# A change to a kernel

A Trainium2 kernel in raw Bass. Each change is traced through the code before it is run; then its result is given, and at the end why.

## The inputs

From the reference program:

~~~python
kernel_name = 'mk_gnn_ffn_d2_gnn_r32_024f51'
~~~

The reference program's inputs, by name, type and shape:

~~~text
x: float32 [3125, 256]
src: int32 [50000]
dst: int32 [50000]
edge_attr_32: float32 [50000, 32]
L0_gnn_We0: float32 [32, 64]
L0_gnn_be0: float32 [64]
L0_gnn_We1: float32 [32, 64]
L0_gnn_be1: float32 [64]
L0_gnn_Wo0: float32 [256]
L0_gnn_bo0: float32 []
L0_gnn_Wo1: float32 [256]
L0_gnn_bo1: float32 []
L0_gnn_Wg0: float32 [256, 256]
L0_gnn_as0: float32 [4, 64]
L0_gnn_ad0: float32 [4, 64]
L0_gnn_Wge0: float32 [64, 256]
L0_gnn_ae0: float32 [4, 64]
L0_gnn_bg0: float32 [256]
L0_gnn_Wg1: float32 [256, 256]
L0_gnn_as1: float32 [1, 256]
L0_gnn_ad1: float32 [1, 256]
L0_gnn_Wge1: float32 [64, 256]
L0_gnn_ae1: float32 [1, 256]
L0_gnn_bg1: float32 [256]
L0_ffn_gate_w: float32 [256, 8]
L0_ffn_gate_b: float32 [8]
L0_ffn_w1: float32 [8, 256, 1024]
L0_ffn_b1: float32 [8, 1024]
L0_ffn_w2: float32 [8, 1024, 256]
L0_ffn_b2: float32 [8, 256]
L1_gnn_lin_w: float32 [1, 256]
L1_gnn_lin_b: float32 [1]
L1_ffn_W_fx: float32 [256, 512]
L1_ffn_b_fx: float32 [512]
L1_ffn_W_x: float32 [256, 512]
L1_ffn_b_x: float32 [512]
L1_ffn_W_slice: float32 [64, 64]
L1_ffn_b_slice: float32 [64]
L1_ffn_W_q: float32 [64, 64]
L1_ffn_W_k: float32 [64, 64]
L1_ffn_W_v: float32 [64, 64]
L1_ffn_W_out: float32 [512, 256]
L1_ffn_b_out: float32 [256]
L1_ffn_temperature: float32 [1, 8, 1, 1]
~~~

## The kernel

This version passes the check below. Parts that the changes do not touch are left out, as marked.

~~~python
from contextlib import ExitStack
import concourse.bass as bass
from concourse import mybir
P = 128
N, E, D = 3125, 50000, 256
NB = -(-N // P)
NP = NB * P
ET = -(-(-(-E // P)) // 14) * 14
RING = 140
PAIRS = ET // 2
QUADS, HELD = ET // 4, RING // 4
FLIGHT = 8
# ... lines 13 to 30 left out
def after(count):
    return count + 1
# ... lines 33 to 100 left out
def graph_tables(nc, g, io):
    with ExitStack() as ctx:
# ... lines 103 to 115 left out
        loaded, linked, hot, used = s.sem("loaded"), s.sem("linked"), s.sem("hot"), s.sem("used")
# ... lines 117 to 127 left out
        with s.block() as block:
# ... lines 129 to 140 left out
            def _(dve):
# ... lines 142 to 151 left out
                nc.vector.memset(zero16[:, 0:1], 0.0).then_inc(used, 1)
# ... lines 153 to 159 left out
                def group(n, half):
                    dve.wait_ge(used, after(n))
# ... lines 162 to 211 left out
            def _(pe):
# ... lines 213 to 215 left out
                def group(n, half):
# ... lines 217 to 220 left out
                    mm.then_inc(used, 1)
# ... lines 222 to 273 left out
def lagged(eng, step, ahead=1):
    def both(b, i, j):
        following = (b + 2, i, j + 1) if ahead == 2 else (b + 1, 1 - i, j + i)
        step((b, i, j), following if not isinstance(b, int) or b + ahead < NB else None)
# ... lines 278 to 283 left out
def project_nodes(nc, g, io, layer, x_in, normalise):
    H = HEADS[layer]
    F = D // H
    W = D + 2 * H + 1
    with ExitStack() as ctx:
        s = Space(nc, ctx, f"prj{layer}")
# ... lines 290 to 309 left out
        nm = lambda n: io[f"L0_gnn_{n}{layer}"]
# ... lines 311 to 499 left out
class Gather:
    AHEAD = ((60, 70, 70, 70), (34, 42, 46, 58))
    def __init__(self, nc, ctx, g, layer):
        s = Space(nc, ctx, f"gat{layer}")
        self.g, self.sent = g, 0
        self.upto = self.AHEAD[layer]
# ... lines 506 to 526 left out
def lookup(nc, g, layer):
    H = HEADS[layer]
    V = H + 1
    WIDE = V * NB
    GRP = (4, 7)[layer]
# ... lines 532 to 536 left out
    with ExitStack() as ctx:
        s = Space(nc, ctx, f"look{layer}")
# ... lines 539 to 632 left out
def counts(nc, g, io):
    with ExitStack() as ctx:
# ... lines 635 to 650 left out
        hot, used = ([s.sem(f"{n}{k}") for k in range(2)] for n in ("hot", "used"))
        summed, read, stored = ([s.sem(f"{n}{i}") for i in range(2)] for n in ("summed", "read", "stored"))
# ... lines 653 to 655 left out
        with s.block() as block:
# ... lines 657 to 670 left out
            def _(dve):
# ... lines 672 to 685 left out
                def visit(p, w, then=None):
                    for k in range(2):
                        dve.wait_ge(used[k], after(p + w))
# ... lines 689 to 704 left out
            def _(act):
# ... lines 706 to 708 left out
                def visit(p, w):
                    slot = (p + w) % 2
                    act.wait_ge(used[0], after(p + w))
# ... lines 712 to 736 left out
            def _(pe):
                edges["tensor"](pe)
                for k in range(2):
                    pe.sem_inc(used[k], 1)
                pe.wait_ge(ready, after(1))
                first = 0
                for w in range(NW):
# ... lines 744 to 749 left out
                    with pe.Fori(first, last + 1) as p:
                        for k in range(2):
# ... lines 752 to 758 left out
                            mm.then_inc(used[k], 1)
# ... lines 760 to 764 left out
def edge_weights(nc, g, io, layer):
    H = HEADS[layer]
    first_head = sum(HEADS[:layer])
    chunks = [(c, min(P, ET - c)) for c in range(0, ET, P)]
    with ExitStack() as ctx:
        s = Space(nc, ctx, f"wts{layer}")
# ... lines 771 to 773 left out
        before, here, tail = dsts[:, 0:ET], dsts[:, ET:], dsts[:, :].bitcast(F32)
# ... lines 775 to 931 left out
def aggregate(nc, g, io, layer, out_dram):
    H = HEADS[layer]
# ... lines 934 to 936 left out
    with ExitStack() as ctx:
        s = Space(nc, ctx, f"agg{layer}")
# ... lines 939 to 941 left out
        msg = None if layer else s.sb("msg", [P, 2, 4 * R])
        residuals = [g.x_norm] if layer == 0 else [g.x_mid, g.x_norm, io["x"]]
        own = [s.sb(f"own{i}", [P, ROW]) for i in range(SLOTS3)]
        res = [s.sb(f"res{i}", [P, len(residuals), D]) for i in range(SLOTS3)]
        looped, y, inv = ([s.sb(f"{n}{i}", [P, w]) for i in range(2)] for n, w in (("looped", R), ("y", D), ("inv", H)))
        bias, zero = s.sb("bias", [P, D]), s.sb("zero", [P, P])
        apart, far = s.sb("apart", [P, 2, P]), s.sem("far")
        acc = [s.ps(f"acc{i}") for i in range(2)]
        summed, read, finished, consts, linked, zeroed, self_made, turned_up = (
            s.sem(n) for n in ("summed", "read", "finished", "consts", "linked", "zeroed", "self_made", "turned_up"))
        ready, used, stored = ([s.sem(f"{n}{k}") for k in range(2)] for n in ("ready", "used", "stored"))
        loaded = [s.sem(f"loaded{i}") for i in range(SLOTS3)]
        n_loads = 1 + len(residuals)
        heads = lambda t: t.rearrange("p (h f) -> p h f", h=H)
        row_of = lambda b: slice(b * P, (b + 1) * P)
        def last_quad(eng, b):
            return eng.value_load(g.tile_quads[0:1, b + 1:b + 2], min_val=0, max_val=QUADS - 1)
        with s.block() as block:
            @block.gpsimd
            def _(pool):
                g.gather.on_gpsimd(pool, PAIRS)
            @block.sync
            def _(sp):
                g.gather.on_sync(sp)
            @block.scalar
            def _(act):
                act.dma_start(bias[:, :], across(io[f"L0_gnn_bg{layer}"], D)).then_inc(consts, 16)
                def load(b):
                    i = b % SLOTS3
                    act.dma_start(own[i][:, :], g.hx_rows[row_of(b), :]).then_inc(loaded[i], 16)
                    for n, src in enumerate(residuals):
                        act.dma_start(res[i][:, n, :], src[row_of(b), :]).then_inc(loaded[i], 16)
                def make_self(b):
                    act.wait_ge(loaded[b % SLOTS3], after(16 * n_loads * (b // SLOTS3 + 1)))
                    if b >= 2:
                        act.wait_ge(summed, after(b - 1))
                    for h in range(H):
                        cols = slice(h * (F + 1), (h + 1) * (F + 1))
                        act.activation(looped[b % 2][:, cols], own[b % SLOTS3][:, cols], ACT.Copy,
                                       scale=g.w_self[:, b, h:h + 1]).then_inc(self_made, 1)
                def store(b):
                    act.wait_ge(finished, after(b + 1))
                    if not layer:
                        act.activation(y[b % 2][:, :], y[b % 2][:, :], ACT.Relu).then_inc(turned_up, 1)
                        act.wait_ge(turned_up, after(b + 1))
                    act.dma_start(out_dram[row_of(b), :], y[b % 2][:, :]).then_inc(stored[b % 2], 16)
                def visit(q, b):
                    act.wait_ge(ready[1], after(q + b))
                    for n in range(2):
                        away = act.activation(apart[:, n, :], g.nodes[:, row_of(b)], ACT.Abs,
                                              bias=at(g.dst_f, 4 * q + 2 + n), scale=-1.0)
                    away.then_inc(far, 1)
                    act.wait_ge(far, after(q + b + 1))
                    act.wait_ge(used[1], after(q + b))
                    act.activation(oh[1][:, :, :], apart[:, :, :], ACT.Relu, scale=-1.0,
                                   bias=g.ones[:, 0:1]).then_inc(ready[1], 1)
                load(0)
                first = 0
                for b in range(NB):
                    make_self(b)
                    if b >= 2:
                        store(b - 2)
                    if b + 1 < NB:
                        if b >= 2:
                            act.wait_ge(self_made, after(H * (b - 1)))
                        load(b + 1)
                    if not layer:
                        last = last_quad(act, b)
                        visit(first, b)
                        with act.If(last > first):
                            with act.Fori(first + 1, last + 1) as q:
                                visit(q, b)
                        first = last
                store(NB - 2)
                store(NB - 1)
                for i in range(2):
                    act.wait_ge(stored[i], after(16 * TURNS[i]))
            @block.vector
            def _(dve):
                dve.memset(zero[:, :], 0.0).then_inc(zeroed, 1)
                link = Linked(dve, linked)
                dve.wait_ge(consts, after(16))
# ... lines 1024 to 1030 stand in the diff
                            at(ring, q % HELD).rearrange("p (k f) -> p k f", f=F + 1),
                            g.w_cols[:, bass.ds(4 * q, 4), 0:H].rearrange("p k h -> p (k h)").unsqueeze(2)
                            .to_broadcast([P, 4 * H, F + 1]), ALU.mult)
                        if frees:
                            weighted.then_inc(freed, 1)
                    for k in range(2 if layer else 1):
                        dve.wait_ge(used[k], after(q + b))
                        if layer:
                            if frees and k == 1:
                                dve.sem_inc(freed, 1)
                            for n in range(2):
                                tile = 4 * q + 2 * k + n
                                hot = dve.tensor_scalar(oh[k][:, n, :], g.nodes[:, row_of(b)], at(g.dst_f, tile),
                                                        at(g.w_cols, tile)[:, 0:1], ALU.is_equal, ALU.mult)
                        else:
                            hot = dve.tensor_tensor(
                                oh[k][:, :, :], g.nodes[:, row_of(b)].unsqueeze(1).to_broadcast([P, 2, P]),
                                g.dst_f[:, bass.ds(4 * q + 2 * k, 2)].unsqueeze(2).to_broadcast([P, 2, P]), ALU.is_equal)
                        hot.then_inc(ready[k], 1)
                        if then and not k:
                            found = then()
                    return found
                def prepare(b):
                    i = b % SLOTS3
                    dve.wait_ge(loaded[i], after(16 * n_loads * (b // SLOTS3 + 1)))
                    base = res[i][:, 0, :]
                    link(dve.tensor_tensor(base, base, bias[:, :], ALU.add))
                    for n in range(1, len(residuals)):
                        link(dve.tensor_tensor(base, base, res[i][:, n, :], ALU.add))
                def finish(b):
                    i = b % 2
                    base = res[b % SLOTS3][:, 0, :]
                    sums = heads(acc[i][:, 0:R])
                    dve.wait_ge(summed, after(b + 1))
                    dve.wait_ge(stored[i], after(16 * (b // 2)))
                    link(dve.reciprocal(inv[i][:, :], sums[:, :, F]))
                    if layer:
                        dve.scalar_tensor_tensor(y[i][:, :], acc[i][:, 0:D], inv[i][:, 0:1], base, ALU.mult,
                                                 ALU.add).then_inc(finished, 1)
                        dve.wait_ge(finished, after(b + 1))
                        dve.sem_inc(read, 1)
                    else:
                        link(dve.tensor_tensor(heads(y[i][:, :]), sums[:, :, 0:F],
                                               inv[i][:, :].unsqueeze(2).to_broadcast([P, H, F]), ALU.mult))
                        dve.sem_inc(read, 1)
                        dve.tensor_tensor(y[i][:, :], y[i][:, :], base, ALU.add).then_inc(finished, 1)
                first = 0
                last = visit(first, 0, False, lambda: last_quad(dve, 0))
                for b in range(NB):
                    prepare(b)
                    with dve.If(last > first):
                        with dve.Fori(first + 1, last + 1) as q:
                            visit(q, b, True)
                    if b:
                        finish(b - 1)
                    if b + 1 < NB:
                        first, last = last, visit(last, b + 1, False, lambda: last_quad(dve, b + 1))
                finish(NB - 1)
            @block.tensor
            def _(pe):
                pe.wait_ge(zeroed, after(1))
                first = 0
                for b in range(NB):
                    sums = acc[b % 2][:, 0:R]
                    if b >= 2:
                        pe.wait_ge(read, after(b - 1))
                    pe.wait_ge(self_made, after(H * (b + 1)))
                    pe.matmul(sums, g.ident[:, :], looped[b % 2][:, :], start=True, stop=False, skip_group_check=True)
                    last = last_quad(pe, b)
                    with pe.Fori(first, last + 1) as q:
                        rows = at(ring, q % HELD) if layer else at(msg, (q + b) % 2)
                        for k in range(2):
                            pe.wait_ge(ready[k], after(q + b + 1))
                            for n in range(2):
                                t = (2 * k + n) * (ROW if layer else R)
                                mm = pe.matmul(sums, oh[k][:, n, :], rows[:, t:t + R], start=False, stop=False,
                                               skip_group_check=True)
                            mm.then_inc(used[k], 1)
                    pe.matmul(acc[b % 2][:, 0:1], zero[:, :], zero[:, 0:1], start=False, stop=True,
                              skip_group_check=True).then_inc(summed, 1)
                    first = last
# ... lines 1112 to 1133 left out
        logits, hot, number, work, before = (cube(n) for n in ("logits", "hot", "number", "work", "before"))
# ... lines 1135 to 1548 left out
        kept, saved, came, summed, read = ([s.sem(f"{n}{i}") for i in range(2)] for n in (
            "kept", "saved", "came", "summed", "read"))
# ... lines 1551 to 1963 left out
def main_program(nc, io, out):
    with ExitStack() as whole:
# ... lines 1966 to 1981 left out
        with ExitStack() as counted:
            with ExitStack() as graph:
# ... lines 1984 to 1994 left out
                for layer, target in enumerate((g.x_mid, g.x_gnn)):
                    if layer:
                        project_nodes(nc, g, io, layer, g.x_mid, False)
                    with ExitStack() as held:
                        words = ET * SW + 2 * NB * SW
                        room = held.enter_context(nc.sbuf_tensor(f"room{layer}", [P, words], F32))
                        g.per_edge = room[:, 0:ET * SW].rearrange("p (j c) -> p j c", c=SW)
                        g.spare = room[:, ET * SW:ET * SW + 2 * NB * SW].rearrange("p (n b c) -> p n b c", n=2, c=SW)
                        g.gather = Gather(nc, held, g, layer)
                        lookup(nc, g, layer)
                        g.w_cols = held.enter_context(nc.sbuf_tensor(f"w_cols{layer}", [P, ET, 4], F32))
                        g.nodes = held.enter_context(nc.sbuf_tensor(f"nodes{layer}", [P, NP], F32))
                        edge_weights(nc, g, io, layer)
                        aggregate(nc, g, io, layer, target)
# ... lines 2009 to 2049 left out
~~~

## The check

Each version is built for the chip and then run in the instruction-level simulator with its race detector on. The run must end, and the outputs must be finite and agree with the reference within bounds. A version can fail by a data race, a semaphore race, a deadlock, NaN or inf, wrong values, a read of memory that it has not written, or a refusal by the build. The simulator fills memory that was never written with NaN and refuses most reads of bytes that still belong to an earlier tile. The race detector takes semaphore waits and drains, with what follows from them, as order. Queue order serves between TensorE's matmuls and transposes, except in the row-tile case below; on another engine it does not order a compute instruction's write after an earlier compute instruction's read, whatever the distance. It also counts as data races, when nothing orders them, two engines on one PSUM bank and 32-partition quadrant, reads included; two matmuls from different row tiles of one tiling mode into one bank and quadrant; and two Pool instructions in which different Q7 cores both read or both write the same 16 partitions, the cores being counted from each operand's start partition. A wait on an engine's compute instruction covers its earlier compute instructions. Most reads of SBUF or PSUM bytes last written under another tensor's name are refused, padding included.

## Change 1, to the kernel above

~~~diff
--- before.py
+++ after.py
@@ -1024,7 +1024,7 @@
                 def visit(q, b, frees, then=None):
                     found = None
                     dve.wait_ge(in_order, after(q + 1))
-                    if not layer:
+                    if not layer and not (isinstance(q, int) and q + b == 0):
                         dve.wait_ge(used[1], after(q + b - 1))
                         weighted = dve.tensor_tensor(
                             at(msg, (q + b) % 2).rearrange("p (k f) -> p k f", f=F + 1),
~~~

### Trace

1. There is one hunk, in `visit` of the `block.vector` part of `aggregate`. The guard `if not layer:` becomes `if not layer and not (isinstance(q, int) and q + b == 0):`. It governs `dve.wait_ge(used[1], after(q + b - 1))`, the `weighted` multiply that writes `at(msg, (q + b) % 2)`, and the optional `weighted.then_inc(freed, 1)`. It touches `msg`, `used[1]` and `freed`, with reads of `ring` and `g.w_cols`. No shape or allocation changes.

2. Which calls are skipped? In layer 0, DVE starts with `first = 0` and `last = visit(first, 0, False, lambda: last_quad(dve, 0))`, so q is the Python integer 0 and b is 0: the new condition excludes this call. The loop calls `visit(q, b, True)` take the variable of `dve.Fori(first + 1, last + 1)`, a run-time value. The calls `visit(last, b + 1, False, ...)` pass the result of `value_load`, and b + 1 is at least 1, so q + b is not 0 there. Exactly one visit loses its body. In layer 1 `not layer` was already false, so nothing changes.

3. Is the lost wait needed? `after(count)` returns count + 1, so at q + b = 0 the wait was `used[1] >= after(-1)`, that is 0. It passes on any value, so its loss alone is harmless.

4. Does a semaphore count shift? `frees` is False in the skipped call, so `weighted.then_inc(freed, 1)` was never issued there. The rest of the visit runs: `dve.wait_ge(used[0], after(0))`, the `tensor_tensor` into `oh[0]` with `ALU.is_equal`, `hot.then_inc(ready[0], 1)`, then `then()` supplies `found`. `range(2 if layer else 1)` gives only k = 0 on DVE; `ready[1]` comes from ACT's `visit(first, b)`, once from the `far` side and once counted by the `oh[1]` write. ACT does not wait on `weighted`. All counts match the version before, so nothing new hangs.

5. One detail of step 4 is corrected: `away.then_inc(far, 1)` raises `far`, and only the `oh[1]` Relu raises `ready[1]`, so it is one increment per visit. The conclusion about counts stands.

6. Who reads slot 0 of `msg` for quad 0 of block 0? PE issues the `looped[0]` matmul with `start=True`, loads `last`, and enters `pe.Fori(first, last + 1)` at q = 0, b = 0. `rows = at(msg, (q + b) % 2)` is slot 0. It waits `ready[0] >= after(1)`, which DVE's `hot` still satisfies, then `pe.matmul(sums, oh[k][:, n, :], rows[:, t:t + R], ...)` reads columns 0 to R and R to 2R of slot 0; k = 1 reads the other two quarters after `ready[1]`. All 4R columns of slot 0 are therefore read.

7. Has anything written those bytes before? `msg` is created in this call by `s.sb("msg", [P, 2, 4 * R])`. Among the printed instructions of `aggregate`, GpSimd and SP run the gather, ACT writes `bias`, `own`, `res`, `looped`, `y`, `apart` and `oh[1]`, and DVE clears only `zero`. The only writer of `msg` is `weighted`. The gather fills `ring`, as the multiply's input `at(ring, q % HELD)` shows; its body is left out, but it is built by `Gather(nc, held, g, layer)` before `msg` exists, so it cannot hold that tensor.

8. Could a later visit fill slot 0 in time? The next writer of slot 0 is the visit with q + b = 2. It waits `used[1] >= after(1)`, which counts PE's finished first visit. The write is ordered after PE's q = 0 read, so it cannot come first. The middle trip is sound: q + b = 5 writes slot 1 under `used[1] >= after(4)`, and PE reads slot 1. The last quad of the last block follows the same rule. The waits leave no new race, since PE's read of slot 0 has simply no producer.

9. How does this surface? The bytes either were never written, hence NaN, or hold an earlier scope's tensor under another name, and reading those is refused. If the read went through on NaN, the zero entries of the one-hot would not mask it, and block 0's sums would turn NaN; but the read precedes any output. PSUM is not otherwise disturbed.

10. Forecast: the fault is certain on every schedule. The first visit in layer 0 leaves slot 0 of `msg` unwritten and PE's matmul at q = 0 reads it. The first report expected is a read of unwritten or foreign memory; NaN in `sums` is the second possibility. Races and deadlock rank far below.

Verdict before the run: it reads memory that it has not written, or goes out of bounds (chance of passing: 2 in 100).

### Result

The version read memory that it had not written, or went out of bounds.

~~~text
RuntimeError: Attempt to read data for sbuf tensor agg0_msg (id: 129) accessed memory that's potentially conflicting with
  - wts0_u (line 54, 
~~~

## Trying a fix

Steps 6, 7 and 9 found it: `agg0_msg` (id 129) is layer 0's `msg`, read by PE at q = 0, and `wts0_u` is the foreign tensor of an earlier scope, `edge_weights`. The message is cut after line 54. The multiply must run again; only its wait is idle.

~~~diff
--- before.py
+++ after.py
@@ -1025,6 +1025,7 @@
                     found = None
                     dve.wait_ge(in_order, after(q + 1))
-                    if not layer and not (isinstance(q, int) and q + b == 0):
-                        dve.wait_ge(used[1], after(q + b - 1))
+                    if not layer:
+                        if not (isinstance(q, int) and q + b == 0):
+                            dve.wait_ge(used[1], after(q + b - 1))
                         weighted = dve.tensor_tensor(
                             at(msg, (q + b) % 2).rearrange("p (k f) -> p k f", f=F + 1),
~~~

The first visit again writes all of slot 0 of `msg`, and the later `hot` increment of `ready[0]`, which PE awaits, covers that write. Only a wait for `after(-1)`, that is 0, is left out; it held back nothing, and slot 0 has no earlier reader. No increment and no allocation differs from the passing version. The remaining risk is small: a left-out helper that depends on the number of waits. Chance of passing: 97 in 100.

The patched version passed the check.

The two runs together show that the multiply is needed on the first visit and that its wait there is not; the patched version was not run on a chip. The patch cures the fault and keeps the part of the change that held, the skipped wait. It adds no order and gives up no overlap that the passing version had. The forecast's left-out helper was a guess.

## Why change 1 failed

The check's rule decides it: most reads of bytes last written under another tensor's name are refused, and PE's matmul read of slot 0 is one of them. Before the change, the first visit's `weighted` filled slot 0 of `msg` ahead of `hot`, and PE's wait on `ready[0]` covered both, since a wait on an engine's compute instruction covers its earlier compute instructions.

A chip would be harmed too (not run): the first quad's messages would be replaced by stale bytes, which the code settles.

The trace in hindsight. Step 7 decided it, with step 6: one writer of `msg`, and PE reading all of slot 0. Step 4 is false in "once from the `far` side and once counted by the `oh[1]` write": `away` raises `far`, and `ready[1]` gets one increment per visit, as step 5 says. Step 8's claim that `after(1)` counts PE's finished first visit rests on the semaphores' starting value, in left-out lines. The result settles step 9's doubt: the bytes belonged to another tensor, and the refusal came rather than NaN. The patched version passed, so the first fault hid no second one that this check finds.

To carry over. When a guard is widened to skip a first-trip wait, check what else it encloses: a producer skipped while its consumer's semaphore is still raised leaves the first read without data.
